# A change to a kernel

A Trainium2 kernel in raw Bass. Each change is traced through the code before it is run; then its result is given, and at the end why.

## The inputs

From the reference program:

~~~python
kernel_name = 'mk_prb_d1_jaxref_r8_866db7'
~~~

The reference program's inputs, by name, type and shape:

~~~text
L0_attn_x: float32 [8, 512, 128]
L0_attn_w_qkv: float32 [128, 3072]
L0_attn_w_out: float32 [1024, 128]
L0_attn_b_out: float32 [128]
L0_attn_logit_scale: float32 [16, 1, 1]
L0_ffn_Wqkv: float32 [6, 128, 3072]
L0_ffn_q_scale: float32 [6, 64]
L0_ffn_k_scale: float32 [6, 64]
L0_ffn_Wo: float32 [6, 1024, 128]
L0_ffn_ln_g: float32 [6, 128]
L0_ffn_ln_b: float32 [6, 128]
L0_ffn_W1: float32 [6, 128, 682]
L0_ffn_b1: float32 [6, 682]
L0_ffn_W2: float32 [6, 341, 128]
L0_ffn_b2: float32 [6, 128]
~~~

## The kernel

This version passes the check below. Parts that the changes do not touch are left out, as marked.

~~~python
from contextlib import ExitStack
import numpy as np
import concourse.bass as bass
from concourse import mybir
P = 128
ALU = mybir.AluOpType
ACT = mybir.ActivationFunctionType
F32 = mybir.dt.float32
I32 = mybir.dt.int32
BF16 = mybir.dt.bfloat16
X = mybir.AxisListType.X
DIM = 128
H, DH = 16, 64
PAIRS = H // 2
INNER = H * DH
WIN = 32
KEYS = 2 * WIN
CST = 3 * 128 + KEYS
SEQ = 512
NU = SEQ // P
NW = P // WIN
QK_SCALE = 8.0
MAX_LOG_SCALE = float(np.log(1.0 / 0.01))
NORM_FLOOR = 1e-24
EPS = 1e-5
FH = int(DIM * 4 * 2 / 3)
CH = [P, P, FH - 2 * P]
NC = len(CH)
ONES_ROW = 96
NEG = -1e30
RS = 11
RS_POOL = 12
STEPS = PAIRS * NU
NB_ = 8
FOLD = {(0, 3): 0, (1, 0): 1, (1, 2): 2, (1, 3): 3}
class Turn:
    def __init__(self, l, b, c, v, first=False, last=False):
        self.l, self.b, self.c, self.v, self.first, self.last = l, b, c, v, first, last
        self.static = isinstance(b, int)
# ... lines 40 to 55 left out
    def turn_of(self, b, c):
        return self.static and self.b == b and self.c == c
    def batch(self, d):
        return (self.b + d) % NB_ if self.static else self.b + d
def build(nc, x_in, consts, a_logit, a_bout, a_wqk, a_wv, a_wo, l_wqk, l_wv, l_wo, l_scale, l_w1, l_w2, l_small, out, xd, accd):
    NB = x_in.shape[0]
    L = l_w1.shape[0]
    NBLK = NB * NU
    assert NB == NB_ and L % 2 == 0
    x_dram = x_in.rearrange("b (k p) d -> p (b k) d", p=P)
    out_dram = out.rearrange("b (k p) d -> b p k d", p=P)
    with ExitStack() as ctx:
        def sb(name, shape, dt=F32):
            return ctx.enter_context(nc.sbuf_tensor(name, shape, dt))
        credits = {}
        def sem(name, credit=0):
            s = ctx.enter_context(nc.semaphore(name))
            credits[name] = (s, credit)
            return s
        def at(name, n):
            return n + credits[name][1]
        x = sb("x", [P, NBLK * DIM])
        acc = sb("acc", [P, NBLK * DIM])
        xnT = sb("xnT", [P, SEQ])
        xs = sb("xs", [P, NU, DIM])
        xT = sb("xT", [P, 2, DIM])
        zero = sb("zero", [WIN, DIM])
        xw = sb("xw", [P, NU, NW, DIM])
# ... lines 84 to 87 left out
        qT = sb("qT", [P, PAIRS, P])
        kpad = sb("kpad", [P, H, WIN + SEQ])
        es = sb("es", [P, INNER])
        pn = sb("pn", [P, INNER])
        pT = sb("pT", [P, PAIRS, P])
        y = sb("y", [P, H, P])
        wm = sb("wm", [P, 4 * INNER])
        wv = sb("wv", [P, PAIRS, DIM])
        wo = sb("wo", [P, PAIRS, DIM])
        cst = sb("cst", [P, CST])
        tab = sb("tab", [P, 2, NU, 2, DH])
        tabl = sb("tabl", [P, 2, NU, 2, DH])
        qks = sb("qks", [P, 2, DH])
# ... lines 101 to 105 left out
        rt = sb("rt", [P, 2 * H])
        mx = sb("mx", [P, H])
        den = sb("den", [P, H])
        rden = sb("rden", [P, H])
        sc = sb("sc", [P, H])
# ... lines 111 to 120 stand in the diff
        srn = sb("srn", [P, 2, NU, 2])
        amx = sb("amx", [P, NU, 2])
        anm = sb("anm", [P, NU, 2])
        aden = sb("aden", [P, NU, 2])
        ardn = sb("ardn", [P, NU, 2])
        fhalf = sb("fhalf", [P, NU])
        frn = sb("frn", [P, NU])
        frt = sb("frt", [P, NU])
        xsh = sb("xsh", [P, NU, DIM])
        w1 = sb("w1", [P, 2 * FH])
        w1s = sb("w1s", [P, 2 * FH])
        w2 = sb("w2", [P, NC, DIM])
        sm = sb("sm", [P, 2 + 2 * NC])
        b1s = sb("b1s", [P, 2 * NC])
        fh = sb("fh", [P, NC, SEQ])
        ident = cst[:, 0:P]
        t1 = t12[:, 0:2 * INNER]
        t2 = t12[:, 2 * INNER:4 * INNER]
# ... lines 139 to 144 stand in the diff
        qTA, kTA = (qk[:].rearrange("p (i v c) -> p i v c", i=2, v=2)[:, i] for i in range(2))
        sqA = sq[:, 0:INNER]
        vA = y[:].rearrange("p (v k) d -> p v k d", v=4)
        oTA = es[:].rearrange("p (v c) -> p v c", v=2)
        xnn = pn[:, 0:SEQ]
        fnt = xnT[:]
        fg = qk[:, 0:SEQ]
        fxn = qk[:, 3 * SEQ:4 * SEQ]
        ps = ctx.enter_context(nc.psum_tensor("ps", [P, 8 * 512], F32))
        def bank(n, w=1):
            return ps[:, 512 * n:512 * (n + w)]
        pool0, pool1, pool2, pool3 = bank(0, 2), bank(2, 2), bank(4, 2), bank(6, 2)
        ps_x = bank(1)
# ... lines 158 to 163 stand in the diff
        s_w1 = sem("s_w1")
        s_w2 = sem("s_w2")
        s_xd = sem("s_xd")
        s_accd = sem("s_accd")
        s_accr = sem("s_accr")
        s_wqs = sem("s_wqs")
        s_avg = sem("s_avg")
        s_mask = sem("s_mask")
        s_row = sem("s_row")
        s_zero = sem("s_zero")
        s_sc = sem("s_sc")
        s_m = sem("s_m")
        s_msb = sem("s_msb")
        s_tab = sem("s_tab")
        s_rs = sem("s_rs")
        l_fl = sem("l_fl")
        l_gs = sem("l_gs")
# ... lines 181 to 187 stand in the diff
        a_xtsb = sem("a_xtsb")
        a_p = sem("a_p")
        a_qk = sem("a_qk")
        a_sq = sem("a_sq")
        a_ss = sem("a_ss")
# ... lines 193 to 197 left out
        a_dev = sem("a_dev")
# ... lines 199 to 207 left out
        a_e = sem("a_e")
# ... lines 209 to 221 left out
        l_xt = sem("l_xt")
# ... lines 223 to 254 left out
        f_zero = sem("f_zero")
# ... lines 256 to 272 left out
        def keys(odd, u):
            rows = slice(odd * DH, (odd + 1) * DH)
            return (kpad[rows].rearrange("p (a s) c -> p a s c", s=2)[:, :, odd, WIN + u * P:WIN + (u + 1) * P],
                    pool2[rows].rearrange("p (h c) -> p h c", h=PAIRS))
        def layers(eng, turn):
            def layer(l, v, first=False, last=False):
                for b in range(-1 if first else 0, 2):
                    for c in range(NU):
                        turn(Turn(l, b, c, v, first, last))
                with eng.Fori(2, NB - 1) as b:
                    for c in range(NU):
                        turn(Turn(l, b, c, v, first, last))
                for b in range(NB - 1, NB + 2 if last else NB):
                    for c in range(NU):
                        turn(Turn(l, b, c, v, first, last))
            layer(0, 0, first=True)
            with eng.Fori(0, L // 2 - 1) as pair:
                layer(pair * 2 + 1, 1)
                layer(pair * 2 + 2, 0)
            layer(L - 1, 1, last=True)
        def periods(b, first, last):
            for a in range(-2 if first else 0, PAIRS + 3 if last else PAIRS):
                yield a, b * PAIRS + a, lambda d, a=a: (not first or a + d >= 0) and (not last or a + d < PAIRS)
        def all_batches(eng, attend):
            attend(0, True, False)
            with eng.Fori(1, NB - 1) as b:
                attend(b, False, False)
            attend(NB - 1, False, True)
        def past(eng, s, n):
# ... lines 302 to 309 stand in the diff
        def slot(h):
            return h % 2 * PAIRS + h // 2
        def heads(ap, n):
            return ap.rearrange("p (h d) -> p h d", h=n)
        def newton(pool, done, count, root, half, tmp, steps=range(RS_POOL)):
            const = c15[:, 0:root.shape[-1]]
            for step in steps:
                to, a, b, op = ((tmp, root, root, ALU.mult), (tmp, tmp, half, ALU.mult),
                                (tmp, const, tmp, ALU.subtract), (root, root, tmp, ALU.mult))[step % 4]
# ... lines 319 to 351 stand in the diff
                sp.dma_start(wqkL[v], layer_row(l_wqk, l)).then_inc(s_wq, 16)
            def layer_value_output(l):
                sp.dma_start(wv[:].rearrange("p h d -> p (h d)"), layer_row(l_wv, l)).then_inc(s_wvo, 16)
                sp.dma_start(wo[:].rearrange("p h d -> p (h d)"), layer_row(l_wo, l)).then_inc(s_wvo, 16)
            def layer_scales(l):
                sp.dma_start(qks[:].rearrange("p a d -> p (a d)"),
                             l_scale[bass.ds(l, 1)].rearrange("a n -> (a n)").partition_broadcast(P)).then_inc(s_wqs, 16)
# ... lines 359 to 361 left out
            def layer_down(l):
                sp.dma_start(w2[:].rearrange("p c d -> p (c d)"), layer_row(l_w2, l)).then_inc(s_w2, 16)
            def store_tokens(b):
                rows = x[:, bass.ds(b * SEQ, SEQ)].rearrange("p (k d) -> p k d", k=NU)
                to = xd[bass.ds(b, 1)].rearrange("a n d -> (a n) d")
# ... lines 367 to 375 stand in the diff
            sp.wait_ge(s_zero, 1)
            for b in range(NB):
                sp.dma_start(xd[b, 0:WIN], zero[:]).then_inc(s_xd, 16)
                sp.dma_start(xd[b, WIN:WIN + 1, DH:DIM], zero[0:1, DH:DIM]).then_inc(s_xd, 16)
            def store_sums(b):
                sp.wait_ge(a_acc, (b + 1) * PAIRS)
                sp.dma_start(accd[:, b * SEQ:(b + 1) * SEQ], acc[:, b * SEQ:(b + 1) * SEQ]).then_inc(s_accd, 16)
            for b in range(NB):
                if b >= 2:
                    store_sums(b - 2)
                sp.wait_ge(a_xcp, at("a_xcp", b + 1))
                store_tokens(b)
            sp.wait_ge(a_p, 2 * NB * PAIRS)
            layer_projection(0, 0)
            store_sums(NB - 2)
            sp.wait_ge(s_xd, 64 * NB)
# ... lines 392 to 401 stand in the diff
                        sp.wait_ge(l_xt, NU)
                    rows = xd[bass.ds(s.batch(1), 1)].rearrange("a n d -> (a n) d")
                    sp.dma_start(xs[:, c], rows[WIN + c * P:WIN + (c + 1) * P]).then_inc(l_xs[c], 16)
                if c == 2 and s.ffn(2) and not s.finishes():
                    sp.wait_ge(s_xd, 32 * (2 * NB + s.f2 + 1))
                if s.has(3):
                    u = (c + 3) % NU
                    rows = xd[bass.ds(s.batch(c > 0), 1)].rearrange("a n d -> (a n) d")
                    for twice in range(2):
                        for old in range(2):
                            lo = twice * KEYS + (1 - old) * WIN
                            key0 = u * P + (1 - old) * WIN
                            sp.dma_start(xw[lo:lo + WIN, u],
                                         rows[key0:key0 + P].rearrange("(w k) d -> k w d", w=NW)).then_inc(l_xw[u], 16)
                if s.turn_of(0, 0) and not s.last:
                    sp.wait_ge(s_m, (s.l + 1) * NU)
# ... lines 418 to 423 stand in the diff
                if s.turn_of(1, 2) and not s.first:
                    sp.wait_ge(f_o, s.l * NB)
                    layer_down(s.l)
                if s.turn_of(1, 2) and s.last:
                    sp.wait_ge(l_o, s.l * NBLK)
                    sp.dma_start(wm[:], accd[:]).then_inc(s_accr, 16)
                if s.turn_of(NB - 1, 0) and not s.last:
                    sp.wait_ge(f_bs, s.l + 1)
                    layer_up(s.l + 1)
                if c == 1 and s.ffn(2):
                    if s.finishes():
                        b = s.batch(-2)
                        sp.wait_ge(s_fin, b + 1)
                        sp.dma_start(out_dram[bass.ds(b, 1)].rearrange("b p k d -> p (b k) d"),
                                     x[:, bass.ds(b * SEQ, SEQ)].rearrange("p (k d) -> p k d", k=NU)).then_inc(s_out, 16)
# ... lines 439 to 441 left out
                if c == 3 and s.has(0):
                    b = s.batch(0)
                    rows = x[:, bass.ds(b * SEQ, SEQ)].rearrange("p (k d) -> p k d", k=NU)
                    sp.wait_ge(l_x, t + 1)
                    sp.dma_start(xsh[:, :, 0:DH], rows[:, :, 0:DH]).then_inc(f_ld, 16)
                    sp.dma_start(xsh[1:P, :, DH:DIM], rows[0:P - 1, :, DH:DIM]).then_inc(f_ld, 16)
                    sp.dma_start(xsh[0:1, 1:NU, DH:DIM], rows[P - 1:P, 0:NU - 1, DH:DIM]).then_inc(f_ld, 16)
            layers(sp, turn)
            sp.wait_ge(s_out, 16 * NB)
        @block.gpsimd
        def _(pool):
            nc.gpsimd.memset(zero[:], 0.0).then_inc(s_zero, 1)
            nc.gpsimd.memset(c15[:], 1.5).then_inc(s_avg, 1)
            pool.wait_ge(s_avg, 1)
            def copy_batch(b):
                pool.wait_ge(a_xn, b + 1)
                nc.gpsimd.tensor_copy(x[:, bass.ds(b * SEQ, SEQ)], xnn).then_inc(a_xcp, 1)
            def attend(b, first, last):
                for a, i, has in periods(b, first, last):
                    for j in range(NU):
# ... lines 462 to 466 left out
                        if has(0 if j else -1):
                            t, v = i * NU + j - 1, (j - 1) % NU
                            pool.wait_ge(a_rd, t + 1)
                            nc.gpsimd.tensor_tensor(eA[:, v], eA[:, v], ardn[:, v].unsqueeze(2).to_broadcast([P, 2, SEQ]),
                                                    ALU.mult).then_inc(a_pn, 1)
                        if a == 5 and j == 0 and not last:
# ... lines 473 to 475 left out
            pool.wait_ge(a_acc, NB * PAIRS)
            nc.gpsimd.memset(kpad[:], 0.0).then_inc(s_zero, 1)
            def turn(s):
                c, t = s.c, s.t
                if s.has(1):
                    pool.wait_ge(l_rd, t + 2)
                    past(pool, l_pt, t + 1)
                    nc.gpsimd.tensor_tensor(heads(pn[:], H), heads(es[:], H),
                                            rden[:].unsqueeze(2).to_broadcast([P, H, KEYS]), ALU.mult).then_inc(l_p, 1)
                if s.has(3):
                    pool.wait_ge(l_rq, t + 4)
                    nc.gpsimd.tensor_tensor(t1[:, 0:INNER], t1[:, 0:INNER], t2[:, 0:INNER], ALU.add).then_inc(l_rotq, 1)
                    pool.wait_ge(l_rk, t + 4)
                    nc.gpsimd.tensor_tensor(t1[:, INNER:2 * INNER], t1[:, INNER:2 * INNER], t2[:, INNER:2 * INNER],
                                            ALU.add).then_inc(l_rotk, 1)
                    pool.wait_ge(l_gs, t + 4)
                    newton(pool, l_rs, t + 3, rn[:], ss[:], rt[:])
                if c == 0 and s.ffn(1):
                    n = s.f1
                    pool.wait_ge(f_gs, n + 1)
                    newton(pool, f_rs, n, frn[:], fhalf[:], frt[:])
                    past(pool, f_xt, n)
                    nc.gpsimd.tensor_tensor(heads(fnt, NU), xsh[:], agg[:, :, 0:1].to_broadcast([P, NU, DIM]),
                                            ALU.subtract).then_inc(f_dv, 1)
                    pool.wait_ge(f_dv, n + 1)
                    pool.wait_ge(f_rs, (n + 1) * RS_POOL)
                    nc.gpsimd.tensor_tensor(heads(fnt, NU), heads(fnt, NU), frn[:].unsqueeze(2).to_broadcast([P, NU, DIM]),
                                            ALU.mult).then_inc(f_xn, 1)
# ... lines 504 to 510 stand in the diff
            act.wait_ge(s_sc, 1)
            act.activation(sc[:], sc[:], ACT.Exp).then_inc(s_sc, 1)
            act.wait_ge(s_sc, 2)
            def copy_tokens(b):
                act.wait_ge(a_xt, b + 1)
                act.activation(xnT[:], ps_a, ACT.Copy).then_inc(a_xtsb, 1)
            def attend(b, first, last):
                for a, i, has in periods(b, first, last):
                    for j in range(NU):
                        if a == 6 and j == 0 and not last:
                            copy_tokens(b + 1)
                        if j == 1 and has(1):
                            act.wait_ge(a_tq, i + 2)
                            act.activation(qTA[:, (a + 1) % 2], ps_a, ACT.Copy).then_inc(a_qT, 1)
                        if j == 1 and has(2):
# ... lines 526 to 528 left out
                            act.activation(qkA[:, a % 2, 0:2].rearrange("p u c -> p (u c)"), ps_b, ACT.Copy).then_inc(a_qk, 1)
                        if j == 3 and has(2):
# ... lines 531 to 533 left out
                            act.activation(vA[:, (a + 2) % 4].rearrange("p k d -> p (k d)"), ps_b, ACT.Copy).then_inc(a_vsb, 1)
                        if has(-1 if j < 2 else 0):
                            n, v = i * NU + j - 2, (j - 2) % NU
                            p = n // NU if isinstance(n, int) else i - (j < 2)
# ... lines 538 to 540 left out
                            act.activation(pTA[:, (a - (j < 2)) % 2, 0, :, v * P:(v + 1) * P],
                                           ps_pt.rearrange("p (k q) -> p k q", k=NU), ACT.Copy).then_inc(a_pT0, 1)
                        if j == 1 and has(2):
# ... lines 544 to 546 left out
                            act.activation(sqA[:, 0:SEQ], qkA[:, a % 2, 0:2].rearrange("p u c -> p (u c)"),
                                           ACT.Square).then_inc(a_sq, 1)
                        if j == 2 and has(2):
                            n = i + 2
                            act.wait_ge(a_p, n * 2 + 2)
                            act.activation(qkA[:, a % 2, 2:4].rearrange("p u c -> p (u c)"), ps_a, ACT.Copy).then_inc(a_qk, 1)
                            act.wait_ge(a_qk, n * 2 + 2)
                            act.activation(sqA[:, SEQ:2 * SEQ], qkA[:, a % 2, 2:4].rearrange("p u c -> p (u c)"),
                                           ACT.Square).then_inc(a_sq, 1)
                        if has(0):
                            t = i * NU + j
                            act.wait_ge(a_nm, t + 1)
                            past(act, a_pt1, t - 3)
                            for h in range(2):
# ... lines 561 to 566 stand in the diff
                return act.activation(y[:].rearrange("p (a s) (w q) -> p s w a q", s=2, w=NW)[:, odd],
                                      src.rearrange("p (w a q) -> p w a q", w=NW, a=PAIRS), ACT.Copy)
            def gelu(n, c, layer):
                if c == 0:
                    act.wait_ge(f_bs, layer)
                act.wait_ge(f_u, n * NC + (c + 1))
                past(act, f_h, n * NC + c)
                act.activation(fg[0:CH[c], :], bank(7)[0:CH[c], :], ACT.Gelu,
                               bias=b1s[0:CH[c], NC + c:NC + c + 1]).then_inc(f_g, 1)
            def turn(s):
# ... lines 577 to 581 left out
                if s.has(2):
                    act.wait_ge(l_tq, t + 3)
                    past(act, l_s, t + 2)
                    act.activation(qT[:].rearrange("p h c -> p (h c)"), pool0, ACT.Copy).then_inc(l_qT, 1)
                    act.wait_ge(l_tk, t + 3)
                    act.activation(*keys(0, (c + 2) % NU), ACT.Copy)
                    act.activation(*keys(1, (c + 2) % NU), ACT.Copy).then_inc(l_kT, 1)
                part = fold_part(s)
                if part is not None:
                    n, v, q = part
                    act.wait_ge(s_m, n * NU + q + 1)
                    act.activation(mhL[v][:, q * 4:(q + 1) * 4].rearrange("p h d -> p (h d)"), ps_x, ACT.Copy).then_inc(s_msb, 1)
                if c == 0 and s.ffn(2):
                    gelu(s.f2, 2, None)
                if c == 1 and s.ffn(1):
                    act.wait_ge(f_xt, s.f1 + 1)
                    act.activation(fxn, bank(6), ACT.Copy).then_inc(f_T, 1)
                if c >= 2 and s.ffn(1):
                    gelu(s.f1, c - 2, s.l + (0 if s.first_batch() else 1))
                if s.has(1):
                    act.wait_ge(l_pt, t + 2)
                    past(act, l_y, t + 1)
                    act.activation(pT[:].rearrange("p h c -> p (h c)"), pool2, ACT.Copy).then_inc(l_pT, 1)
                if s.has(4):
                    act.wait_ge(l_xt, t + 5)
                    past(act, l_pk, t + 3)
                    act.activation(xT[:, c % 2], ps_x[:, 0:P], ACT.Copy).then_inc(l_xT, 1)
# ... lines 609 to 616 left out
                if s.has(4):
                    act.wait_ge(l_pq, t + 5)
                    past(act, l_ss, t + 4)
                    act.activation(sq[:, 0:INNER], pool3, ACT.Square).then_inc(l_sqq, 1)
            act.wait_ge(s_zero, 2)
# ... lines 622 to 659 stand in the diff
            def attend(b, first, last):
                for a, i, has in periods(b, first, last):
                    for j in range(NU):
                        if j == 0 and has(-3):
                            n = i - 3
                            tokens = acc[:, bass.ds((b - (a < 3)) * SEQ, SEQ)]
                            dve.wait_ge(a_o, n + 1)
                            if (a - 3) % PAIRS == 0:
# ... lines 668 to 670 left out
                            nc.vector.tensor_tensor(tokens, tokens, ps_b, ALU.add).then_inc(a_acc, 1)
# ... lines 672 to 676 left out
                        if has(0 if j else -1):
                            t, v = i * NU + j - 1, (j - 1) % NU
                            dve.wait_ge(a_e, t + 1)
                            nc.vector.reciprocal(ardn[:, v], aden[:, v]).then_inc(a_rd, 1)
                        if has(0):
                            t = i * NU + j
                            dve.wait_ge(a_s, t + 1)
                            nc.vector.tensor_reduce(amx[:, j], bank(j % 2 * 2, 2).rearrange("p (s k) -> p s k", s=2), X,
# ... lines 685 to 688 left out
                            nc.vector.scalar_tensor_tensor(out=anm[:, j], in0=amx[:, j], scalar=-1.0, in1=srn[:, a % 2, j],
                                                           op0=ALU.mult, op1=ALU.mult).then_inc(a_nm, 1)
# ... lines 691 to 701 left out
                        if j == 2 and has(1):
                            n, v = i + 1, (a + 1) % 2
                            c = (a + 1) % PAIRS
                            root = arn[:].rearrange("p (u c) -> p u c", u=NU)
                            dve.wait_ge(a_rs, (n + 1) * RS_POOL)
                            nc.vector.tensor_tensor(srn[:, v], root[:, :, 0:2], sc[:, 2 * c:2 * c + 2].unsqueeze(1)
                                                    .to_broadcast([P, NU, 2]), ALU.mult).then_inc(a_sr, 1)
                            keysA = qkA[:, v, :, P:2 * P].rearrange("p u (h d) -> p u h d", h=2)
                            nc.vector.tensor_tensor(keysA, keysA, root[:, :, 2:4].unsqueeze(3).to_broadcast([P, NU, 2, DH]),
                                                    ALU.mult).then_inc(a_kn, 1)
                        if j == 3 and has(2):
                            n = i + 2
                            dve.wait_ge(a_sq, 2 * n + 2)
                            nc.vector.tensor_reduce(ass[:], heads(sqA, NU * 4), X, ALU.add).then_inc(a_ss, 1)
                            dve.wait_ge(a_ss, n + 1)
                            nc.vector.tensor_scalar(ass[:], ass[:], NORM_FLOOR, 0.5, ALU.max, ALU.mult).then_inc(a_fl, 1)
# ... lines 718 to 726 stand in the diff
                nc.vector.tensor_tensor(tabl[:, 0].rearrange("p b c d -> p b (c d)"), tab[:, 0].rearrange("p b c d -> p b (c d)"),
                                        qks[:].rearrange("p c d -> p (c d)").unsqueeze(1).to_broadcast([P, NU, 2 * DH]),
                                        ALU.mult)
                for lo, hi in ((0, DH // 2), (DH // 2, 0)):
                    t = nc.vector.tensor_tensor(tabl[:, 1, :, :, lo:lo + DH // 2], tab[:, 1, :, :, lo:lo + DH // 2],
                                                qks[:, :, hi:hi + DH // 2].unsqueeze(1).to_broadcast([P, NU, 2, DH // 2]),
                                                ALU.mult)
                t.then_inc(s_tab, 1)
                dve.wait_ge(s_tab, l + 1)
            def rotate(i, u, src, done):
                half = slice(i * INNER, (i + 1) * INNER)
                q3, t13, t23 = heads(src, H), heads(t1[:, half], H), heads(t2[:, half], H)
                nc.vector.tensor_tensor(t13, q3, tabl[:, 0, u, i].unsqueeze(1).to_broadcast([P, H, DH]), ALU.mult)
                for lo, hi in ((0, DH // 2), (DH // 2, 0)):
                    sine = nc.vector.tensor_tensor(
                        t23[:, :, lo:lo + DH // 2], q3[:, :, hi:hi + DH // 2],
                        tabl[:, 1, u, i, lo:lo + DH // 2].unsqueeze(1).to_broadcast([P, H, DH // 2]), ALU.mult)
                sine.then_inc(done, 1)
            def statistics(n):
                dve.wait_ge(f_ld, (n + 1) * 48)
                for k in range(NU):
# ... lines 748 to 754 stand in the diff
                dve.wait_ge(f_mv, n + 1)
                nc.vector.tensor_scalar(fhalf[:], agg[:, :, 1], EPS, 0.5, ALU.add, ALU.mult).then_inc(f_hv, 1)
                dve.wait_ge(f_hv, n + 1)
                nc.vector.tensor_scalar(frn[:].bitcast(I32), fhalf[:].bitcast(I32), -0.5, float(0x5F3759DF - (1 << 22)),
                                        ALU.mult, ALU.add).then_inc(f_gs, 1)
            def gate(n, c):
                dve.wait_ge(f_g, n * NC + (c + 1))
                if c == 0:
                    past(dve, f_o, n)
                nc.vector.scalar_tensor_tensor(out=fh[0:CH[c], c], in0=bank(6)[0:CH[c], :], scalar=b1s[0:CH[c], c:c + 1],
                                               in1=fg[0:CH[c], :], op0=ALU.add, op1=ALU.mult).then_inc(f_h, 1)
            def ffn_bias(l):
                dve.wait_ge(s_w1, (l + 1) * 32)
                past(dve, f_u, l * NB * NC)
                nc.vector.tensor_scalar(w1s[:], w1[:], sm[:, 0:1], None, ALU.mult).then_inc(f_w, 1)
                dve.wait_ge(f_b, l + 1)
                for half in range(2):
                    c0 = half * NC
                    nc.vector.tensor_tensor(b1s[:, c0:c0 + NC - 1], sm[:, 2 + c0:1 + c0 + NC], ps_x[:, c0:c0 + NC - 1], ALU.add)
                    last = nc.vector.tensor_tensor(b1s[0:CH[-1], c0 + NC - 1:c0 + NC], sm[0:CH[-1], 1 + c0 + NC:2 + c0 + NC],
                                                   ps_x[0:CH[-1], c0 + NC - 1:c0 + NC], ALU.add)
                last.then_inc(f_bs, 1)
                dve.wait_ge(f_bs, l + 1)
            def turn(s):
                c, t = s.c, s.t
                if s.has(1):
                    dve.wait_ge(l_e, t + 2)
                    nc.vector.tensor_reduce(den[:], heads(es[:], H), X, ALU.add).then_inc(l_den, 1)
                    dve.wait_ge(l_den, t + 2)
                    nc.vector.reciprocal(rden[:], den[:]).then_inc(l_rd, 1)
                if s.turn_of(NB - 1, 1) and not s.last:
                    scale_tables(s.l + 1)
                if s.has(3):
# ... lines 788 to 793 left out
                    nc.vector.tensor_reduce(ss[:], heads(sq[:], 2 * H), X, ALU.add).then_inc(l_ss, 1)
                    dve.wait_ge(l_ss, t + 4)
                    nc.vector.tensor_scalar(ss[:], ss[:], NORM_FLOOR, 0.5, ALU.max, ALU.mult).then_inc(l_fl, 1)
                    dve.wait_ge(l_fl, t + 4)
                    nc.vector.tensor_scalar(rn[:].bitcast(I32), ss[:].bitcast(I32), -0.5, float(0x5F3759DF - (1 << 22)),
                                            ALU.mult, ALU.add).then_inc(l_gs, 1)
                if c == 0 and s.ffn(1):
                    statistics(s.f1)
                if s.has(0):
                    dve.wait_ge(l_o, t + 1)
                    xb = x[:, bass.ds((s.b * NU + c) * DIM, DIM)]
                    nc.vector.tensor_tensor(xb, xb, ps_o, ALU.add).then_inc(l_x, 1)
                if c == 0 and s.ffn(2):
                    gate(s.f2, 2)
                if c == 1 and s.ffn(2):
                    n = s.f2
                    dve.wait_ge(f_o, n + 1)
                    xb = x[:, bass.ds(s.batch(-2) * SEQ, SEQ)]
                    nc.vector.tensor_tensor(xb, xb, bank(7), ALU.add).then_inc(f_x, 1)
                    if s.finishes():
                        dve.wait_ge(f_x, n + 1)
                        dve.wait_ge(s_accr, 16)
                        nc.vector.tensor_tensor(xb, xb, wm[:, bass.ds(s.batch(-2) * SEQ, SEQ)], ALU.add).then_inc(s_fin, 1)
                if s.turn_of(1, 1):
# ... lines 818 to 820 left out
                if s.has(2):
                    dve.wait_ge(l_s, t + 3)
                    nc.vector.tensor_reduce(mx[:], heads(pool1, H), X, ALU.max).then_inc(l_mx, 1)
                    dve.wait_ge(l_mx, t + 3)
                    past(dve, l_p, t + 2)
                    nc.vector.tensor_tensor(heads(es[:], H), heads(pool1, H),
                                            mx[:].unsqueeze(2).to_broadcast([P, H, KEYS]), ALU.subtract).then_inc(l_sub, 1)
                if s.has(3):
                    dve.wait_ge(l_rs, (t + 4) * RS_POOL)
                    dve.wait_ge(l_rotq, t + 4)
                    dve.wait_ge(l_rotk, t + 4)
                    past(dve, l_tk, t + 3)
                    nc.vector.tensor_tensor(heads(qn[:], 2 * H), heads(t1, 2 * H),
                                            rn[:].unsqueeze(2).to_broadcast([P, 2 * H, DH]), ALU.mult).then_inc(l_qn, 1)
            scale_tables(0)
# ... lines 836 to 850 stand in the diff
                                         wqkL[v][:, i * INNER + s * 512:i * INNER + (s + 1) * 512], start=True, stop=True)
                return m
            def transposes(i, pool, src):
# ... lines 854 to 863 stand in the diff
                for u in range(NU):
                    t = nc.tensor.transpose(ps_a[:, u * P:(u + 1) * P], xnn[:, u * P:(u + 1) * P], ident)
                t.then_inc(a_xt, 1)
            def attend(b, first, last):
                for a, i, has in periods(b, first, last):
                    for j in range(NU):
                        if has(0):
# ... lines 871 to 874 left out
                            past(pe, a_e, t - 1)
                            for h in range(2):
                                rows = slice(h * DH, (h + 1) * DH)
                                m = nc.tensor.matmul(bank(j % 2 * 2 + h), qTA[rows, a % 2, j * P:(j + 1) * P], kTA[rows, a % 2],
                                                     start=True, stop=True)
                            m.then_inc(a_s, 1)
                        if a == 6 and j == 0 and not last:
# ... lines 882 to 891 left out
                        if has(-2 if j < 2 else -1):
# ... lines 893 to 899 left out
                            for h in range(2):
                                cols = slice(h * DH, (h + 1) * DH)
# ... lines 902 to 938 left out
                        if j < 2 and has(2):
                            n, c = i + 2, (a + 2) % PAIRS
                            if j == 0:
                                if (a + 2) % PAIRS == 0:
                                    pe.wait_ge(a_xtsb, b + (1 if first and a < 0 else 2))
                                past(pe, a_acc, i - 2)
                                past(pe, a_vsb, n)
                            elif has(1):
# ... lines 947 to 952 left out
                        if j == 3 and has(-2):
# ... lines 954 to 956 left out
                                pe.wait_ge(a_vsb, i + 3)
                            else:
                                past(pe, a_acc, n)
                            for u in range(NU):
# ... lines 961 to 966 stand in the diff
                for w in range(NW):
                    for odd in range(2):
                        rows = slice(odd * KEYS, (odd + 1) * KEYS)
                        m = nc.tensor.matmul(pools[odd][:, w * PAIRS * WIN:(w + 1) * PAIRS * WIN], xw[rows, u, w],
                                             pT[rows, :, w * WIN:(w + 1) * WIN], start=True, stop=True)
                return m
            def ffn_transpose(n):
                pe.wait_ge(f_xn, n + 1)
                past(pe, f_h, n * NC)
                for k in range(NU):
                    t = nc.tensor.transpose(bank(6)[:, k * P:(k + 1) * P], fnt[:, k * P:(k + 1) * P], ident)
                t.then_inc(f_xt, 1)
            def ffn_up(n, c):
                pe.wait_ge(f_T, n + 1)
                past(pe, f_x, n)
                past(pe, f_h, n * NC + c)
                for half in range(2):
                    m = nc.tensor.matmul(bank(6 + half)[0:CH[c], :],
                                         w1s[:, half * FH + c * P:half * FH + c * P + CH[c]], fxn, start=True, stop=True)
                m.then_inc(f_u, 1)
            def ffn_down(n):
                pe.wait_ge(f_h, (n + 1) * NC)
                for k in range(NU):
                    for c in range(NC):
                        rows = P if c < NC - 1 else ONES_ROW + 1
                        m = nc.tensor.matmul(bank(7)[:, k * DIM:(k + 1) * DIM], fh[0:rows, c, k * P:(k + 1) * P],
                                             w2[0:rows, c], start=(c == 0), stop=(c == NC - 1))
                m.then_inc(f_o, 1)
            def ffn_bias(l):
                pe.wait_ge(s_w1, (l + 1) * 32)
                for half in range(2):
                    for c in range(NC):
                        col = half * NC + c
                        m = nc.tensor.matmul(ps_x[0:CH[c], col:col + 1],
                                             w1[:, half * FH + c * P:half * FH + c * P + CH[c]], sm[:, 1:2], start=True, stop=True)
                m.then_inc(f_b, 1)
            def turn(s):
# ... lines 1004 to 1013 left out
                if s.has(0):
# ... lines 1015 to 1018 left out
                    if s.turn_of(0, 0):
                        pe.wait_ge(s_msb, (s.l + 1) * NU)
# ... lines 1021 to 1057 left out
                if s.has(4):
                    pe.wait_ge(l_xs[c], (s.l * NB + s.b + 2) * 16)
# ... lines 1060 to 1062 left out
                    if part is not None:
                        n, v, q = part
                        pe.wait_ge(s_msb, n * NU + q + 1)
                    if s.turn_of(1, 1):
                        pe.wait_ge(f_bs, s.l + 1)
                    nc.tensor.transpose(ps_x[:, 0:P], xs[:, c], ident).then_inc(l_xt, 1)
                if s.has(2):
# ... lines 1070 to 1081 left out
                    for a in range(PAIRS):
# ... lines 1083 to 1088 left out
                if s.has(1):
                    u = (c + 1) % NU
                    pe.wait_ge(l_pT, t + 2)
                    pe.wait_ge(l_xw[u], (s.l * NB + s.b + (2 if c == 3 else 1)) * 64)
# ... lines 1093 to 1096 left out
                if s.has(4):
                    if c == 0 and s.ffn(2):
                        pe.wait_ge(f_h, (s.f2 + 1) * NC)
# ... lines 1100 to 1103 left out
                    if c >= 2 and s.ffn(1):
                        pe.wait_ge(f_h, s.f1 * NC + (c - 1))
                    pe.wait_ge(l_xT, t + 5)
                    if s.turn_of(NB - 1, 0):
                        pe.wait_ge(s_wq, (s.l + 2) * 16)
                    if s.turn_of(-1, 0):
                        pe.wait_ge(s_wq, 16)
                        pe.wait_ge(a_acc, NB * PAIRS)
                    project(xT[:, c % 2], 0, s.ahead, pool3).then_inc(l_pq, 1)
                    if s.has(2):
                        pe.wait_ge(l_sub, t + 3)
                    else:
# ... lines 1116 to 1121 stand in the diff
    r = (row % WIN)[:, None]
    key = np.arange(KEYS)[None, :]
    first = (row >= WIN)[:, None]
    inside = (r <= key) & (key <= r + WIN) & (~first | (key >= WIN))
    mask = np.where(inside, 0.0, NEG)
    q = np.arange(P)[None, :]
    mine = q % WIN == r
    selects = [np.where(first, mine & (q < WIN), mine & (q >= WIN)), mine & ~first]
    half = np.arange(0, DH, 2, dtype=np.float32)
    inv_freq = (np.float32(1.0) / np.float32(10000.0) ** (half / np.float32(DH))).astype(np.float32)
    t = np.arange(SEQ, dtype=np.float32)
    freqs = t[:, None] * inv_freq[None, :]
    freqs = np.concatenate([freqs, freqs], -1)
    base = (half + np.float32(0.4 * DH)) / np.float32(1.4 * DH)
    scale = base[None, :] ** ((t - SEQ // 2) / np.float32(WIN // 2))[:, None]
    scale = np.concatenate([scale, scale], -1)
    sign = np.where(np.arange(DH) < DH // 2, -1.0, 1.0)
    cos, sin = np.cos(freqs), np.sin(freqs) * sign
    tables = np.stack([np.stack([cos * scale, cos / scale], 1), np.stack([sin * scale, sin / scale], 1)])
    tables = tables.reshape(2, NU, P, 2, DH).transpose(2, 0, 1, 3, 4).reshape(P, -1)
    return np.ascontiguousarray(np.concatenate([np.eye(P), mask] + selects + [tables], 1).astype(np.float32))
def pairs_of_heads(w):
    lead = w.shape[:-2]
    n = w.shape[-1]
    w = w.reshape(*lead, PAIRS, P, n)
    return np.ascontiguousarray(np.moveaxis(w, -3, -2)).reshape(*lead, P, PAIRS * n)
def kernel(**inputs):
# ... lines 1149 to 1155 left out
    w2p = np.zeros((L, NC * P, DIM), np.float32)
    w2p[:, 0:FH] = w2
    w2p[:, (NC - 1) * P + ONES_ROW] = get["L0_ffn_b2"]
    small = np.zeros((L, P, 2 + 2 * NC), np.float32)
# ... lines 1160 to 1185 left out
    xd = nc.dram_tensor("tokens_dram", [x_in.shape[0], WIN + SEQ + WIN, DIM], F32, kind="Internal").ap()
# ... lines 1187 to 1190 left out
~~~

## The check

Each version is built for the chip and then run in the instruction-level simulator with its race detector on. The run must end, and the outputs must be finite and agree with the reference within bounds. A version can fail by a data race, a semaphore race, a deadlock, NaN or inf, wrong values, a read of memory that it has not written, or a refusal by the build. The simulator fills memory that was never written with NaN and refuses most reads of bytes that still belong to an earlier tile. The race detector takes semaphore waits and drains, with what follows from them, as order. Queue order serves between TensorE's matmuls and transposes, except in the row-tile case below; on another engine it does not order a compute instruction's write after an earlier compute instruction's read, whatever the distance. It also counts as data races, when nothing orders them, two engines on one PSUM bank and 32-partition quadrant, reads included; two matmuls from different row tiles of one tiling mode into one bank and quadrant; and two Pool instructions in which different Q7 cores both read or both write the same 16 partitions, the cores being counted from each operand's start partition. A wait on an engine's compute instruction covers its earlier compute instructions. Most reads of SBUF or PSUM bytes last written under another tensor's name are refused, padding included.

## Change 1, to the kernel above

~~~diff
--- before.py
+++ after.py
@@ -111,10 +111,7 @@
         boutb = sb("boutb", [P, DIM])
         st = sb("st", [P, NU, 6])
         agg = sb("agg", [P, NU, 2])
-        mv = sb("mv", [P, NBLK, 2])
-        av = sb("av", [P, NBLK])
-        rstd = sb("rstd", [P, NBLK])
-        artmp = sb("artmp", [P, NBLK])
+        gap = sb("gap", [P, NU])
         ass = sb("ass", [P, NU * 4])
         arn = sb("arn", [P, NU * 4])
         art = sb("art", [P, NU * 4])
@@ -139,6 +136,7 @@
         wqkL = (wm[:, 0:2 * INNER], acc[:, 0:2 * INNER])
         mhL = tuple(a[:, 2 * INNER:4 * INNER].rearrange("p (h d) -> p h d", h=H) for a in (wm, acc))
         wqkA = wqkL[0].rearrange("p (a c) -> p a c", a=PAIRS)
+        wv0, wo0 = (a.rearrange("p u w d -> p (u w d)") for a in (xw[:, 0:2], xw[:, 2:4]))
         eA = t12[:].rearrange("p (j s k) -> p j s k", j=NU, s=2)
         pTA = kpad[:].rearrange("p h c -> p (h c)")[:, 0:4 * NU * SEQ].rearrange("p (v s k q) -> p v s k q", v=2, s=2, k=NU)
         qkA = qn[:].rearrange("p (v u c) -> p v u c", v=2, u=NU)
@@ -158,6 +156,9 @@
         ps_pt, ps_y, ps_a, ps_b = bank(4), bank(5), bank(6), bank(7)
         ps_o = ps[:, 0:DIM]
         s_ld = sem("s_ld")
+        s_x0 = sem("s_x0")
+        s_x = sem("s_x")
+        s_wv0 = sem("s_wv0")
         s_wa = sem("s_wa")
         s_wq = sem("s_wq")
         s_wvo = sem("s_wvo")
@@ -181,7 +182,6 @@
         l_rs = sem("l_rs")
         a_st = sem("a_st")
         a_mv = sem("a_mv")
-        a_mvc = sem("a_mvc", 1)
         a_xn = sem("a_xn")
         a_xcp = sem("a_xcp", 1)
         a_xt = sem("a_xt")
@@ -302,8 +302,6 @@
             if not (isinstance(n, int) and n <= 0):
                 eng.wait_ge(s, n)
         def fold_part(s):
-            if s.static and s.b == -1:
-                return 0, 0, s.c
             if s.static and not s.last and (s.b, s.c) in FOLD:
                 return s.l + 1, 1 - s.v, FOLD[s.b, s.c]
             return None
@@ -319,33 +317,25 @@
                 if step:
                     pool.wait_ge(done, count * RS_POOL + step)
                 nc.gpsimd.tensor_tensor(to, a, b, op).then_inc(done, 1)
-        def rsqrt(src, dst, tmp, calls, pre, const):
-            steps = [0]
-            def link(ins):
-                steps[0] += 1
-                ins.then_inc(s_rs, 1)
-                if steps[0] < RS:
-                    nc.vector.wait_ge(s_rs, calls * RS + steps[0])
-            link(nc.vector.tensor_scalar(src[1], src[0], const, None, pre))
-            v = src[1]
-            link(nc.vector.tensor_scalar(dst.bitcast(I32), v.bitcast(I32), -0.5, float(0x5F3759DF), ALU.mult, ALU.add))
-            for _ in range(3):
-                link(nc.vector.scalar_tensor_tensor(out=tmp, in0=dst, scalar=-0.5, in1=dst, op0=ALU.mult, op1=ALU.mult))
-                link(nc.vector.tensor_tensor(tmp, tmp, v, ALU.mult))
-                link(nc.vector.scalar_tensor_tensor(out=dst, in0=tmp, scalar=1.5, in1=dst, op0=ALU.add, op1=ALU.mult))
         block = ctx.enter_context(nc.Block())
         @block.sync
         def _(sp):
             for s, credit in credits.values():
                 if credit:
                     sp.sem_inc(s, credit)
+            def load_tokens(b, done):
+                sp.dma_start(acc[:, b * SEQ:(b + 1) * SEQ].rearrange("p (k d) -> p k d", k=NU),
+                             x_dram[:, b * NU:(b + 1) * NU, :]).then_inc(done, 16)
+            load_tokens(0, s_x0)
             sp.dma_start(cst[:], consts[:, 0:CST]).then_inc(s_ld, 16)
+            sp.dma_start(wqkL[0], a_wqk).then_inc(s_wa, 16)
+            sp.dma_start(wv[:].rearrange("p h d -> p (h d)"), a_wv).then_inc(s_wa, 16)
+            sp.dma_start(boutb[:], a_bout.partition_broadcast(P)).then_inc(s_ld, 16)
             sp.dma_start(sc[:], a_logit.partition_broadcast(P)).then_inc(s_ld, 16)
-            sp.dma_start(boutb[:], a_bout.partition_broadcast(P)).then_inc(s_ld, 16)
+            sp.dma_start(wo[:].rearrange("p h d -> p (h d)"), a_wo).then_inc(s_wa, 16)
+            for b in range(1, NB):
+                load_tokens(b, s_x)
             sp.dma_start(tab[:].rearrange("p a b c d -> p (a b c d)"), consts[:, CST:]).then_inc(s_ld, 16)
-            for b in range(NB):
-                sp.dma_start(acc[:, b * SEQ:(b + 1) * SEQ].rearrange("p (k d) -> p k d", k=NU),
-                             x_dram[:, b * NU:(b + 1) * NU, :]).then_inc(s_ld, 16)
             def layer_row(ap, l):
                 return ap[bass.ds(l, 1)].rearrange("a p n -> (a p) n")
             def layer_projection(l, v):
@@ -367,9 +357,8 @@
                 sp.dma_start(to[WIN:WIN + SEQ, 0:DH].rearrange("(k p) d -> p k d", p=P), rows[:, :, 0:DH]).then_inc(s_xd, 16)
                 sp.dma_start(to[WIN + 1:WIN + SEQ + 1, DH:DIM].rearrange("(k p) d -> p k d", p=P),
                              rows[:, :, DH:DIM]).then_inc(s_xd, 16)
-            sp.dma_start(wqkL[0], a_wqk).then_inc(s_wa, 16)
-            sp.dma_start(wv[:].rearrange("p h d -> p (h d)"), a_wv).then_inc(s_wa, 16)
-            sp.dma_start(wo[:].rearrange("p h d -> p (h d)"), a_wo).then_inc(s_wa, 16)
+            sp.dma_start(wv0, l_wv[0]).then_inc(s_wv0, 16)
+            sp.dma_start(wo0, l_wo[0]).then_inc(s_wv0, 16)
             layer_up(0)
             layer_down(0)
             layer_scales(0)
@@ -392,10 +381,10 @@
             sp.wait_ge(f_zero, 1)
             def turn(s):
                 c, t = s.c, s.t
+                if s.turn_of(-1, 1):
+                    sp.wait_ge(s_m, NU)
                 if s.turn_of(-1, 2):
                     store_sums(NB - 1)
-                    layer_value_output(0)
-                    sp.wait_ge(s_accd, 16 * NB)
                 if s.has(4):
                     past(sp, l_y, t)
                     if s.first and s.turn_of(0, 0):
@@ -418,6 +407,8 @@
                     layer_value_output(s.l + 1)
                 if s.turn_of(0, 3) and not s.last:
                     past(sp, l_pk, s.l * NBLK)
+                    if s.first:
+                        sp.wait_ge(s_accd, 16 * NB)
                     layer_projection(s.l + 1, 1 - s.v)
                     sp.wait_ge(s_tab, s.l + 1)
                     layer_scales(s.l + 1)
@@ -504,7 +495,7 @@
             layers(pool, turn)
         @block.scalar
         def _(act):
-            act.wait_ge(s_ld, 16 * (4 + NB))
+            act.wait_ge(s_ld, 16 * 4)
             act.activation(mask[:], cst[:, P:P + KEYS].unsqueeze(1).to_broadcast([P, H // 2, KEYS]),
                            ACT.Copy).then_inc(s_mask, 1)
             act.activation(msel[:].rearrange("p a q -> p (a q)"), cst[:, P + KEYS:CST], ACT.Copy).then_inc(s_mask, 1)
@@ -561,6 +552,10 @@
                                 e = act.activation(eA[:, j, h], bank(j % 2 * 2 + h), ACT.Exp, bias=anm[:, j, h:h + 1],
                                                    scale=srn[:, a % 2, j, h:h + 1], accum_out=aden[:, j, h:h + 1])
                             e.then_inc(a_e, 1)
+                        if last and a == PAIRS:
+                            act.wait_ge(s_m, j + 1)
+                            act.activation(mhL[0][:, j * 4:(j + 1) * 4].rearrange("p h d -> p (h d)"), bank(j),
+                                           ACT.Copy).then_inc(s_msb, 1)
             copy_tokens(0)
             all_batches(act, attend)
             def copy_y(odd, src):
@@ -622,38 +617,44 @@
             layers(act, turn)
         @block.vector
         def _(dve):
-            dve.wait_ge(s_ld, 16 * (4 + NB))
-            nc.vector.tensor_scalar(sc[:], sc[:], MAX_LOG_SCALE, None, ALU.min).then_inc(s_sc, 1)
-            nc.vector.memset(xsh[0:1, 0, DH:DIM], 0.0).then_inc(f_zero, 1)
-            nc.vector.memset(fh[DH:P, NC - 1], 0.0).then_inc(s_row, 1)
-            dve.wait_ge(s_row, 1)
-            nc.vector.memset(fh[ONES_ROW:ONES_ROW + 1, NC - 1], 1.0).then_inc(s_row, 1)
-            dve.wait_ge(s_sc, 2)
-            with dve.Fori(0, NB) as b:
+            def token_statistics(b):
+                if isinstance(b, int):
+                    dve.wait_ge(s_x0, 16)
                 for u in range(NU):
-                    if u == 0:
-                        dve.wait_ge(a_mvc, at("a_mvc", b))
                     stat = nc.vector.bn_stats(st[:, u], acc[:, bass.ds(b * SEQ + u * P, P)])
                 stat.then_inc(a_st, 1)
                 dve.wait_ge(a_st, b + 1)
-                nc.vector.memset(rt[:, 0:NU], 0.0)
+                nc.vector.memset(gap[:], 0.0)
                 for u in range(NU):
                     stat = nc.vector.bn_aggr(agg[:, u], st[:, u])
                 stat.then_inc(a_mv, 1)
-                dve.wait_ge(a_mv, at("a_mv", b + 1))
-                nc.vector.tensor_copy(mv[:, bass.ds(b * NU, NU)], agg[:]).then_inc(a_mvc, 1)
-            dve.wait_ge(a_mvc, at("a_mvc", NB))
-            rsqrt((mv[:, :, 1], av[:]), rstd[:], artmp[:], 0, ALU.add, EPS)
-            dve.wait_ge(s_rs, RS)
+            def token_scales(b, steps):
+                v, root, tmp = fhalf[:], frn[:], frt[:]
+                for k in steps:
+                    if k == 0:
+                        dve.wait_ge(a_mv, b + 1)
+                        ins = nc.vector.tensor_scalar(v, agg[:, :, 1], EPS, None, ALU.add)
+                    else:
+                        dve.wait_ge(s_rs, b * RS + k)
+                        if k == 1:
+                            ins = nc.vector.tensor_scalar(root.bitcast(I32), v.bitcast(I32), -0.5, float(0x5F3759DF),
+                                                          ALU.mult, ALU.add)
+                        elif k % 3 == 2:
+                            ins = nc.vector.scalar_tensor_tensor(out=tmp, in0=root, scalar=-0.5, in1=root, op0=ALU.mult, op1=ALU.mult)
+                        elif k % 3 == 0:
+                            ins = nc.vector.tensor_tensor(tmp, tmp, v, ALU.mult)
+                        else:
+                            ins = nc.vector.scalar_tensor_tensor(out=root, in0=tmp, scalar=1.5, in1=root, op0=ALU.add, op1=ALU.mult)
+                    ins.then_inc(s_rs, 1)
             def normalize_tokens(b):
                 tokens = acc[:, bass.ds(b * SEQ, SEQ)]
                 dve.wait_ge(a_xcp, at("a_xcp", b))
                 past(dve, a_xt, b)
-                nc.vector.tensor_tensor(heads(xnn, NU), heads(tokens, NU),
-                                        mv[:, bass.ds(b * NU, NU), 0:1].to_broadcast([P, NU, DIM]), ALU.subtract).then_inc(a_dev, 1)
+                nc.vector.tensor_tensor(heads(xnn, NU), heads(tokens, NU), agg[:, :, 0:1].to_broadcast([P, NU, DIM]),
+                                        ALU.subtract).then_inc(a_dev, 1)
                 dve.wait_ge(a_dev, b + 1)
-                nc.vector.tensor_tensor(heads(xnn, NU), heads(xnn, NU),
-                                        rstd[:, bass.ds(b * NU, NU)].unsqueeze(2).to_broadcast([P, NU, DIM]),
+                dve.wait_ge(s_rs, (b + 1) * RS)
+                nc.vector.tensor_tensor(heads(xnn, NU), heads(xnn, NU), frn[:].unsqueeze(2).to_broadcast([P, NU, DIM]),
                                         ALU.mult).then_inc(a_xn, 1)
                 nc.vector.tensor_tensor(heads(tokens, NU), heads(tokens, NU), boutb[:].unsqueeze(1).to_broadcast([P, NU, DIM]),
                                         ALU.add).then_inc(a_b, 1)
@@ -718,9 +719,23 @@
                             dve.wait_ge(a_fl, n + 1)
                             nc.vector.tensor_scalar(arn[:].bitcast(I32), ass[:].bitcast(I32), -0.5,
                                                     float(0x5F3759DF - (1 << 22)), ALU.mult, ALU.add).then_inc(a_gs, 1)
+                        if a == 2 and j == 1 and not last:
+                            token_statistics(b + 1)
+                        if a == 3 and not last:
+                            token_scales(b + 1, range(3 * j, min(3 * j + 3, RS)))
                         if a == 4 and j == 1 and not last:
                             normalize_tokens(b + 1)
+            token_statistics(0)
+            token_scales(0, range(RS))
+            dve.wait_ge(s_ld, 16 * 4)
             normalize_tokens(0)
+            nc.vector.tensor_scalar(sc[:], sc[:], MAX_LOG_SCALE, None, ALU.min).then_inc(s_sc, 1)
+            nc.vector.memset(xsh[0:1, 0, DH:DIM], 0.0).then_inc(f_zero, 1)
+            nc.vector.memset(fh[DH:P, NC - 1], 0.0).then_inc(s_row, 1)
+            dve.wait_ge(s_row, 1)
+            nc.vector.memset(fh[ONES_ROW:ONES_ROW + 1, NC - 1], 1.0).then_inc(s_row, 1)
+            dve.wait_ge(s_sc, 2)
+            dve.wait_ge(s_x, 16 * (NB - 1))
             all_batches(dve, attend)
             def scale_tables(l):
                 dve.wait_ge(s_wqs, (l + 1) * 16)
@@ -748,7 +763,7 @@
                     stat = nc.vector.bn_stats(st[:, k], xsh[:, k])
                 stat.then_inc(f_st, 1)
                 dve.wait_ge(f_st, n + 1)
-                nc.vector.memset(artmp[:, 0:NU], 0.0)
+                nc.vector.memset(gap[:], 0.0)
                 for k in range(NU):
                     stat = nc.vector.bn_aggr(agg[:, k], st[:, k])
                 stat.then_inc(f_mv, 1)
@@ -836,15 +851,21 @@
             layers(dve, turn)
         @block.tensor
         def _(pe):
-            def fold(n, q):
-                pe.wait_ge(s_wvo, (n + 1) * 32)
+            def products(q, a, b, to_bank):
                 for h in range(H):
                     to = slot(h)
                     if to // 4 == q:
                         rows = slice(h % 2 * DH, (h % 2 + 1) * DH)
-                        m = nc.tensor.matmul(ps_x[:, to % 4 * DIM:(to % 4 + 1) * DIM], wv[rows, h // 2], wo[rows, h // 2],
+                        m = nc.tensor.matmul(to_bank[:, to % 4 * DIM:(to % 4 + 1) * DIM], a[rows, h // 2], b[rows, h // 2],
                                              start=True, stop=True)
                 m.then_inc(s_m, 1)
+            def fold(n, q):
+                pe.wait_ge(s_wvo, n * 32)
+                products(q, wv, wo, ps_x)
+            def fold_first(q):
+                pe.wait_ge(s_wv0, 32)
+                pe.wait_ge(a_e, NB * STEPS - (q < 2))
+                products(q, wv0.rearrange("p (h d) -> p h d", h=PAIRS), wo0.rearrange("p (h d) -> p h d", h=PAIRS), bank(q))
             def project(src, i, v, pool):
                 for s in range(2):
                     m = nc.tensor.matmul(pool[:, s * 512:(s + 1) * 512], src,
@@ -854,10 +875,7 @@
                 for a in range(PAIRS):
                     t = nc.tensor.transpose(pool[:, a * P:(a + 1) * P], src[:, i * INNER + a * P:i * INNER + (a + 1) * P], ident)
                 return t
-            pe.wait_ge(s_ld, 16 * (4 + NB))
-            pe.wait_ge(s_avg, 1)
-            pe.wait_ge(s_mask, 2)
-            pe.wait_ge(s_row, 2)
+            pe.wait_ge(s_ld, 16 * 4)
             pe.wait_ge(s_wa, 48)
             def transpose_tokens(b):
                 pe.wait_ge(a_xn, b + 1)
@@ -961,6 +979,8 @@
                                 m = nc.tensor.matmul(ps_b[:, u * P:(u + 1) * P], oTA[:, a % 2, u * P:(u + 1) * P], wo[:, (a - 2) % PAIRS],
                                                      start=True, stop=True)
                             m.then_inc(a_o, 1)
+                        if last and a == PAIRS:
+                            fold_first(j)
             transpose_tokens(0)
             all_batches(pe, attend)
             def windows_times(u, pools):
@@ -1116,6 +1136,9 @@
                         past(pe, l_rk, t + 4)
                         past(pe, l_sqk, t + 4)
                     project(xT[:, c % 2], 1, s.ahead, pool1).then_inc(l_pk, 1)
+            pe.wait_ge(s_avg, 1)
+            pe.wait_ge(s_mask, 2)
+            pe.wait_ge(s_row, 2)
             layers(pe, turn)
 def constants():
     row = np.arange(P) % KEYS
~~~

### Trace

1. Hunks in order.
- Buffers: `mv`, `av`, `rstd`, `artmp` go and `gap` [P, 4] comes. `wv0`, `wo0` are views of `xw`, 2*4*128 = 1024 columns each.
- Semaphores: `s_x0`, `s_x`, `s_wv0` are added and `a_mvc` removed.
- `fold_part` loses its b == -1 case.
- `rsqrt` is removed. SP reorders its loads and splits the token loads from `s_ld`.
- SP loads `wv0`, `wo0`. Turn (-1,1) waits on `s_m`. The `s_accd` wait moves from (-1,2) to (0,3).
- ACT and PE wait for 64 on `s_ld`. ACT copies banks 0..3 to `mhL[0]` in the last period with a == 8.
- DVE takes statistics per batch in `agg`, `fhalf`, `frn`, `frt`.
- PE gains `products` and `fold_first`, `fold` waits for n*32, and three PE waits move before `layers`.

2. Load counts. `s_ld` receives `cst`, `boutb`, `sc`, `tab`, which is 64. `s_wa` receives three loads, 48. `s_x0` gets 16 and `s_x` gets 7*16 = 112, which equals `16 * (NB - 1)`. DVE reads batch 0 after `s_x0`, and waits for all of `s_x` before `all_batches`. Each wait takes the full total, so no partial DMA completion can meet it.

3. Do the rsqrt steps cover 0..10? With a == 3, j = 0..3 gives 0-2, 3-5, 6-8, 9-10, and RS is 11. Steps 2,5,8 square, 3,6,9 multiply by v, and 4,7,10 update the root, so there are three Newton iterations. Batch 0 ends at 11, batch 1 counts from 11, and batch 7 ends at 88. `normalize_tokens(b)` waits for (b+1)*RS. The values agree with the removed function.

4. Is reuse of the single set ordered on DVE? `agg` for b+1 is written at a == 2, after the `a_dev` wait of batch b and then `a_st`. `frn` was last read by the multiply that increments `a_xn`. The later wait on `a_st` (b+2 for batch b+1) is on a DVE instruction issued after that read, and it covers it. `st` is reused after a wait on `a_mv`. `gap` is never read, and its rewrites lie behind the `a_st` waits and, in the layers, the `f_st` waits. In the layers Pool touches `frn` only after `f_gs`, incremented by DVE.

5. Does the start deadlock? DVE normalizes with `at("a_xcp", 0)` = 1 from the credit, then increments `s_sc`. ACT waits for `s_sc` 1, exponentiates `sc`, and releases DVE's wait for 2. PE's transpose needs `a_xn` and the loads counted on `s_ld` and `s_wa`. No cycle appears.

6. `fold_first` sources. `wv0`, `wo0` are written by two DMAs totalling 32, and PE waits for `s_wv0` 32. They are overwritten by the `xw` loads, first at `has(3)` in turn (-1,1), where SP now waits for `s_m` NU = 4. Four calls of `products` give 4, so that reuse is ordered.

7. `fold_first` destinations. Even score turns use banks 0,1 and odd ones 2,3. t = 254 is the last even turn and t = 255 the last odd one. q < 2 waits for `a_e` 255, q >= 2 for 256. ACT's exponentials follow `a_nm`, so DVE's maxima are covered too. `slot(h)` puts the even heads in q = 0,1 and the odd in q = 2,3, so each bank takes one row tile, 4*128 = 512 columns.

8. Who protects bank 1 afterwards? ACT reads `bank(j)` with `act.wait_ge(s_m, j + 1)`, so at a == 8, j == 1 it reads bank 1. The next PE user is the transpose in turn (-1,0), `nc.tensor.transpose(ps_x[:, 0:P], xs[:, c], ident)`, and `ps_x` is bank 1. Its guard was `pe.wait_ge(s_msb, n * NU + q + 1)` under `part is not None`. With b == -1 removed from `fold_part`, `part` is None there. The remaining explicit `s_msb` wait is in `turn_of(0, 0)`, four turns later.

9. Does another chain supply the order? ACT's last attention product is the `a_pT0` copy at a == 8, j == 1, for the last n (v = 3). The new copy of bank 1 stands after it in that same j, so PE's wait on that increment does not cover the copy. For a = 9, 10 every visible ACT branch is false. The rest of attention goes through PE and DVE, whose `a_acc` work does not need the ACT copies of banks 1..3. SP reaches the `xs` load through `s_xd`, `f_zero` and `a_p`, none of which ACT signals after the copy. `a_acc` NB*PAIRS is waited on by PE only before `project`, and `l_xT` comes only after the transpose. Lines 1060 to 1062 are left out, but no visible wait orders PE's transpose after ACT's read. The Trainium skill's PSUM page states that TensorE and ScalarE on one bank and quadrant at once collide with no arbitration.

10. Banks 2 and 3 by contrast: `project` into pool3 and pool1 comes after `pe.wait_ge(l_xT, t + 5)`. ACT's `xT` copy is queued after all four new copies, so a wait on it covers them. Those two banks close.

11. The moved `s_accd` wait. `fold_part` at (0,3) returns (1, 1, 0), and ACT writes `mhL[1]` part 0, which is `acc` columns 2048..2559, batch 4. The DMA `store_sums(4)` reads those columns. Formerly SP held the layers at (-1,2) until all sums were stored, and later loads carried that order to PE and ACT. Now SP waits in (0,3), after its `xs` load for that turn. PE's `fold(1, 0)` needs `s_wvo` 32, whose loads are issued at (0,0) behind `s_m`, with no `s_accd` wait before them. PE's `l_xw[0]` data comes from SP turn (0,1). No semaphore path from `store_sums(4)` completing to ACT's write is visible. The Trainium skill's DMA page says that transfers through the same queue are not ordered and completion semaphores give the order. This is a second unordered pair, weaker if the detector credits later DMA completions on that queue.

12. `wv`/`wo` reload at (0,0) follows `s_m` 4 and, in the first layer, `l_xt` NU, which PE signals after its attention matmuls. `fold(1)` waits for 32, matching the first reload.

13. Weighing: arithmetic, counts and progress hold. The lost `s_msb` guard leaves ACT's read of bank 1 and PE's first layer transpose unordered, met first. The `acc` overwrite behind `store_sums` comes second. The forecast is a data race on PSUM bank 1, with the unseen lines as the main doubt.

Verdict before the run: it fails with a data race (chance of passing: 13 in 100).

### Result

The version failed with a data race.

~~~text
PsumBankConflict: PSUM bank conflict (core 0): PE WRITE(ps) and the earlier Activation READ(ps) both use PSUM bank 1, partitions 0-31, and nothing orders them: the earlier instruction is Activation instruction #1165 and engine PE is only synchronized with Activation instructions through #1164.
Prior Instruction I-7376 : ACT Activation wait:S[s_m]>=2 out=[dt.float32@wm_set+2560:[[4096, 128], [1, 512]]] in=[dt.float32@ps_set+512:[[4096, 128], [1, 512]], 0, 1, 0] func=ActivationFunctionType.Copy  update:S[s_msb]++1
Current Instruction I-16651 :  PE Matmult wait:S[l_xs0]>=16 out=[dt.float32@ps_set+512:[[4096, 128], [1, 128]]] in=[dt.float32@cst_set:[[448, 128], [1, 128]], dt.float32@xs_set:[[512, 128], [1, 128]]] start_tensor_calc=True stop_tensor_calc=True is_transpose=True tile_size=(128, 128) tile_position=(0, 0)  update:S[l_xt]++1
~~~

## Trying a fix

Steps 8 and 9 found it: Activation #1165, I-7376, is the `bank(1)` copy on `s_m` 2; PE's I-16651 transposes into bank 1 without `s_msb`. PE needs all four copies. Step 11's `acc` overwrite is the same slip: ACT needs `s_accd` itself.

~~~diff
--- before.py
+++ after.py
@@ -586,4 +586,6 @@
                     n, v, q = part
                     act.wait_ge(s_m, n * NU + q + 1)
+                    if s.first:
+                        act.wait_ge(s_accd, 16 * NB)
                     act.activation(mhL[v][:, q * 4:(q + 1) * 4].rearrange("p h d -> p (h d)"), ps_x, ACT.Copy).then_inc(s_msb, 1)
                 if c == 0 and s.ffn(2):
@@ -1086,4 +1088,6 @@
                     if s.turn_of(1, 1):
                         pe.wait_ge(f_bs, s.l + 1)
+                    if s.turn_of(-1, 0):
+                        pe.wait_ge(s_msb, NU)
                     nc.tensor.transpose(ps_x[:, 0:P], xs[:, c], ident).then_inc(l_xt, 1)
                 if s.has(2):
~~~

PE's wait for `s_msb` 4 puts every bank copy before its first layer transpose. ACT's wait for `s_accd` 128 puts all eight stores before the first write to `mhL[1]`. Neither closes a cycle: `fold_first` precedes the transpose, and SP issues the last store in turn (-1,2). The full counts admit no partial DMA completion. The main risk is another race in lines left out, hidden by the first; the counts seen make passing likely. Chance of passing: 85 in 100.

The patched version passed the check.

The pass confirms that `pe.wait_ge(s_msb, NU)` cures the reported pair; the patched version was not run on a chip. "PE needs all four copies" is false: the transpose writes bank 1 alone, whose copy is the second, so `s_msb` 2 is enough for it. "ACT needs `s_accd` itself" is also false, since the `wv`/`wo` loads give that order. That hunk is surplus by this argument.

## Why change 1 failed

The check states the rule and the PSUM page gives its ground: two engines on one bank and quadrant need an order, reads included. Before the change `fold_part` returned `0, 0, s.c` for b == -1, so PE ran `pe.wait_ge(s_msb, n * NU + q + 1)` before those transposes. On a chip nothing enforces the order either: overlap raises `PSUM_COLLISION` and spoils the read. PE's remaining attention work may hide it, but guarantees nothing.

The trace in hindsight. The trace's verdict was right, and steps 8 and 9 decided it. Step 9 left lines 1060 to 1062 unread, and the message settles that they hold no order for this pair.

Step 11 is wrong about its second pair, and step 13 repeats it. `store_sums(4)` only reads `acc`, and the `wv`/`wo` loads of turn (0,0) follow it on SP's queue. Each covers 128 partitions, which the DMA page spreads over 16 engines. Within one ring a later packet's write comes after an earlier packet's read, so `s_wvo` 32 on all engines puts that read first. `fold(1, 0)` waits for 32 and ACT waits on its `s_m`. `layer_projection`, which also overwrites `acc`, still has its `s_accd` wait.

To carry over. When a change moves a PSUM producer and its evacuating copy out of a loop whose guard also held back the bank's next writer, list every wait that hung on that guard. Then check that the bank's next writer is still ordered after the last copy out of that bank, by a wait of its own or through another chain. An order after an earlier instruction of the copying engine is not enough.
